# A change to a kernel

A Trainium2 kernel in raw Bass. Each change is traced through the code before it is run; then its result is given, and at the end why.

## The inputs

From the reference program:

~~~python
kernel_name = 'mk_audio_tower_d1_tok_audfeat512_r4_f71301'
~~~

The reference program's inputs, by name, type and shape:

~~~text
x: float32 [64, 750, 64]
L0_tok_weight: float32 [128, 192]
L0_tok_bias: float32 [1, 128]
L0_attn_f_in_proj: float32 [512, 128]
L0_attn_f_conv_w: float32 [256, 4]
L0_attn_f_conv_b: float32 [256]
L0_attn_f_x_proj: float32 [40, 256]
L0_attn_f_dt_w: float32 [256, 8]
L0_attn_f_dt_b: float32 [256]
L0_attn_f_A_log: float32 [256, 16]
L0_attn_f_Dv: float32 [256]
L0_attn_f_out_proj: float32 [128, 256]
L0_attn_b_in_proj: float32 [512, 128]
L0_attn_b_conv_w: float32 [256, 4]
L0_attn_b_conv_b: float32 [256]
L0_attn_b_x_proj: float32 [40, 256]
L0_attn_b_dt_w: float32 [256, 8]
L0_attn_b_dt_b: float32 [256]
L0_attn_b_A_log: float32 [256, 16]
L0_attn_b_Dv: float32 [256]
L0_attn_b_out_proj: float32 [128, 256]
L0_attn_ln_g: float32 [128]
L0_attn_ln_b: float32 [128]
L0_ffn_W: float32 [7, 160, 160]
L0_ffn_b: float32 [7, 160]
~~~

## The kernel

This version passes the check below. Parts that the changes do not touch are left out, as marked.

~~~python
from contextlib import ExitStack
import concourse.bass as bass
from concourse import mybir
F32 = mybir.dt.float32
BF16 = mybir.dt.bfloat16
ALU = mybir.AluOpType
ACT = mybir.ActivationFunctionType
SEQS, T, DM = 64, 250, 128
K2 = 96
DI, NS, RANK = 256, 16, 8
TAPS = 4
SC = 2
TC = SC * T
NCH = SEQS // SC
PHASES = 2 * NCH
TP, NT = 125, 4
PAD = TAPS - 1
TW = T + 2 * PAD
PAIRS = NS // 2
UNITS = 2 * PAIRS
TOTAL = PHASES * UNITS
RING = 5
HRING = 5
CRING = 3
WRING = 3
XR = 3 * 2 * NS + RANK
DT0 = 3 * 2 * NS
BANK = 512
LEAD = BANK - TC
EPS = 1e-5
EXP_SET = 6
SOFTPLUS_SET = 24
DA_AHEAD = 3
LAG = 3
CONV, GATES, XPROJ, DT, SOFTPLUS, BT, Y0, Y1, U0, U1, UT0, UT1, PARTS, GATED0, GATED1 = 0, 4, 5, 6, 7, 6, 8, 9, 9, 10, 12, 13, 7, 10, 11
YT = (2, 3)
TURN, TAIL0, TAIL1, TOKENS = (0, 11), (0, 13), (0, 15), (1, 15)
STATS_Z, POW_Z, NORM_Z = (0, 1), (0, 3), (0, 7)
ADD_Z, STATS_Q, POW_Q, NORM_Q = (1, 6), (1, 7), (1, 8), (1, 9)
RESIDUAL, STATS_OUT, POW_OUT, NORM_OUT, STORE = (1, 10), (1, 12), (1, 13), (1, 15), (1, 15)
W_ACT = {2: [(-2, 4), (-1, 4)], 4: [(0, 2), (1, 2), (2, 2), (3, 2)], 6: [(6, 3), (7, 2), (8, 3)], 7: [(9, 3), (10, 3), (11, 2)]}
W_POOL = {}
TURNED = sorted(list(W_ACT) + list(W_POOL))
def w_ops(table, m, k):
    found = []
    for r in sorted(table):
        for phase, at in ((m, k), (m + 1, k - UNITS)):
            done = 0
            for step, count in table[r]:
                if step == at and phase < PHASES:
                    found += [(phase, r, n) for n in range(done, done + count)]
                done += count
    return found
def w_before(table):
    found = []
    for r in sorted(table):
        done = 0
        for step, count in table[r]:
            if step < 0:
                found += [(0, r, n) for n in range(done, done + count)]
            done += count
    return found
def w_index(m, r):
    return m * len(TURNED) + TURNED.index(r)
def w_count(table, m, r):
    return m * len(table) + sorted(table).index(r) + 1
def b_products(n):
    m, k = divmod(n, UNITS)
    here = [j for j in range(k + 1) if j // 2 not in TURNED]
    return m * 2 * (PAIRS - len(TURNED)) + len(here)
def front_jobs(m):
    return [(CONV + 1, ("conv", m, 0)), (CONV + 3, ("conv", m, 1)), (GATES, ("gate", m, 0)), (GATES, ("gate", m, 1)),
            (XPROJ, ("xproj", m, 0)), (BT, ("bt", m, 0)), (DT, ("dt", m, 0)), (DT, ("dt", m, 1))]
def all_jobs():
# ... lines 75 to 87 left out
JOB = {j: n for n, j in enumerate(all_jobs())}
def bank_of(*j):
    return JOB[j] % 2
def filled_at(*j):
    return JOB[j] + 1
def drained_at(*j):
    return JOB[j] // 2 + 1
def audio_tower_kernel(nc, x_t, tok_w, tok_b, dirs, ln_g, ln_b, eye, eye3, minus_eye, out):
    with ExitStack() as ctx:
        def sb(name, shape, dt=F32):
            return ctx.enter_context(nc.sbuf_tensor(name, shape, dt))
        def sem(name):
            return ctx.enter_context(nc.semaphore(name))
        tokw = sb("tokw", [K2 + 1, 2, DM])
        lng = sb("lng", [TP, DM])
        lnb = sb("lnb", [TP, DM])
        ident = sb("ident", [128, 128])
        eyes = sb("eyes", [K2, 32])
        pick = sb("pick", [K2, NS, 128], BF16)
        inw = [sb(f"inw{d}", [128, DI]) for d in range(2)]
        convw = [sb(f"convw{d}", [128, TAPS, DI]) for d in range(2)]
        convb = sb("convb", [128, 2, 2])
        xpw = sb("xpw", [128, 2, 2, XR])
        dtw = sb("dtw", [XR, 2, DI])
        dtb = sb("dtb", [128, 2, 2])
        a_neg = sb("a_neg", [128, 2, 2, NS])
        dskip = sb("dskip", [128, 2, 2])
        skipw = sb("skipw", [128, 2, 2, 128])
# ... lines 116 to 130 left out
        delta = [sb(f"delta{j}", [128, 2, TC]) for j in range(2)]
        u = [sb(f"u{j}", [128, 2, TC]) for j in range(2)]
        ut = [sb(f"ut{j}", [TP, NT, DI]) for j in range(2)]
        bt = [sb(f"bt{j}", [TP, NT, NS]) for j in range(2)]
        w = [sb(f"w{j}", [TP, 2, NT, DI]) for j in range(WRING)]
        c_all = sb("c_all", [128, CRING, 2, TC])
        cwb = c_all[:].rearrange("p j n t -> p (j n t)")[:, 0:2 * TAPS * DI].rearrange("p (d k e) -> p d k e", d=2, k=TAPS)
        yts = [sb(f"yts{db}", [TP, NT * 128]) for db in range(2)]
        yg = [sb(f"yg{d}", [128, 2, TC]) for d in range(2)]
        dbl = [sb(f"dbl{j}", [XR, TC]) for j in range(2)]
        da = [sb(f"da{j}", [128, 2 * TC]) for j in range(RING)]
        h = [sb(f"hc{j}", [128, 2 * TC]) for j in range(HRING)]
        s = sb("s", [TP, NT, DM])
        out_sb = sb("out_sb", [TP, NT, DM])
        c_rows = [nc.dram_tensor(f"c_rows{j}", (NS, TC), F32, kind="Internal").ap() for j in range(2)]
        g_ps = [ctx.enter_context(nc.psum_tensor(f"g_ps{j}", [128, 2 * BANK], F32)) for j in range(2)]
        y_ps = [ctx.enter_context(nc.psum_tensor(f"y_ps{j}", [128, BANK], F32)) for j in range(2)]
        m_ps = [ctx.enter_context(nc.psum_tensor(f"m_ps{j}", [128, BANK], F32)) for j in range(2)]
        tokens_loaded = sem("tokens_loaded")
        loaded = sem("loaded")
        setup_dve = sem("setup_dve")
        setup_act = sem("setup_act")
        setup_pool = sem("setup_pool")
        x_loaded = sem("x_loaded")
        c_written = sem("c_written")
        c_ready = [sem(f"c_ready{j}") for j in range(CRING)]
        job_filled = sem("job_filled")
        drained = [sem(f"drained{j}") for j in range(2)]
        ln_step = [sem(f"ln_step{n}") for n in range(3)]
        ln_pow = [sem(f"ln_pow{n}") for n in range(3)]
        ln_ready = [sem(f"ln_ready{n}") for n in range(3)]
        z_ready = sem("z_ready")
        u_ready = sem("u_ready")
        part_step = sem("part_step")
        parts_ready = sem("parts_ready")
        w_act = sem("w_act")
        w_pool = sem("w_pool")
        b_filled = sem("b_filled")
        dbx_ready = sem("dbx_ready")
        da_ready = sem("da_ready")
        scanned = sem("scanned")
        hc_ready = sem("hc_ready")
        summed = sem("summed")
        yt_ready = sem("yt_ready")
        s_ready = sem("s_ready")
        q_ready = sem("q_ready")
        h1_step = sem("h1_step")
        h1_ready = sem("h1_ready")
        out_ready = sem("out_ready")
        out_stored = sem("out_stored")
        block = ctx.enter_context(nc.Block())
        out_v = out.rearrange("(c j p) n -> c p j n", j=NT, p=TP)
        x_v = x_t.rearrange("h p (c t) -> c p h t", t=TC)
        xiw = [h[d][:, 0:DI] for d in range(2)]
        first_loads = [(tokw[0:K2], tok_w.rearrange("h p n -> p h n")), (tokw[K2:K2 + 1, 1, :], tok_b), (ident[:], eye)]
        loads = []
        for d, (in_w, conv_w, conv_b, xproj_w, dt_w, dt_b, a_log, d_skip, out_w) in enumerate(dirs):
            loads += [(xiw[d], in_w[:, 0:DI]), (inw[d][:], in_w[:, DI:2 * DI]), (cwb[:, d], conv_w.partition_broadcast(128)), (convb[:, d], conv_b),
                      (xpw[:, d], xproj_w), (dtw[DT0:XR, d], dt_w), (dtb[:, d], dt_b), (a_neg[:, d], a_log),
                      (dskip[:, d], d_skip), (outw[:, d], out_w)]
        loads += [(eyes[:], eye3), (lng[:], ln_g.partition_broadcast(TP)), (lnb[:], ln_b.partition_broadcast(TP))]
        LOADED = 16 * len(loads)
        SETUP_DVE = 1 + RING + 1 + 1 + 2 * TAPS + 1 + 4
        def states(tile):
            return tile[:, 0:TC], tile[:, TC:2 * TC]
        def across(g):
            return g[:, LEAD:LEAD + 2 * TC]
        def upper(tile):
            return tile.bitcast(BF16).rearrange("p (t two) -> p t two", two=2)[:, :, 1]
        def wait_drained(eng, *j):
            eng.wait_ge(drained[bank_of(*j)], drained_at(*j))
        @block.sync
        def _(sp):
            sp.dma_start(xin[0:K2], x_v[0]).then_inc(x_loaded, 16)
            for dst, src in first_loads:
                sp.dma_start(dst, src).then_inc(tokens_loaded, 16)
            for dst, src in loads:
                sp.dma_start(dst, src).then_inc(loaded, 16)
            def fetch(c):
                sp.wait_ge(job_filled, filled_at("tokens", c - 1, 0))
                sp.dma_start(xin[0:K2], x_v[c]).then_inc(x_loaded, 16)
            def store(c):
                sp.wait_ge(out_ready, c + 1)
                sp.dma_start(out_v[c], out_sb[:]).then_inc(out_stored, 16)
            def write_c(m):
                wait_drained(sp, "xproj", m, 0)
                if m > 1:
                    sp.wait_ge(hc_ready, UNITS * (m - 1))
                sp.dma_start(c_rows[m % 2], dbl[m % 2][64 + NS:K2, :]).then_inc(c_written, 16)
            def spread_c(pair):
                m, r = divmod(pair, PAIRS)
                if r == 0:
                    sp.wait_ge(c_written, 16 * (m + 1))
                if pair >= CRING:
                    sp.wait_ge(hc_ready, 2 * (pair - CRING) + 2)
                rows = c_rows[m % 2][2 * r:2 * r + 2, :]
                sp.dma_start(c_all[:, pair % CRING], rows.partition_broadcast(128)).then_inc(c_ready[pair % CRING], 16)
            fetch(1)
            write_c(0)
            fetch(2)
            sp.wait_ge(setup_dve, SETUP_DVE)
            for pair in range(CRING):
                spread_c(pair)
            for m in range(PHASES):
                i, d = divmod(m, 2)
                for k in range(UNITS):
                    if i > 0 and (d, k) == STORE:
                        store(i - 1)
                    if k == XPROJ + 1 and m + 1 < PHASES:
                        write_c(m + 1)
                    pair = (UNITS * m + k - 3) // 2 + CRING
                    if k % 2 == 1 and CRING <= pair < PHASES * PAIRS:
                        spread_c(pair)
                    if (d, k) == TOKENS and i + 3 < NCH:
                        fetch(i + 3)
            store(NCH - 1)
            sp.wait_ge(out_stored, 16 * NCH)
        @block.tensor
        def _(pe):
            def bank(*j):
                if JOB[j] >= 2:
                    pe.wait_ge(drained[bank_of(*j)], drained_at(*j) - 1)
                return m_ps[bank_of(*j)]
            def turned(dst, src, rows, first=True, last=True):
                return pe.matmul(dst, src, ident[0:rows, 0:rows], start=first, stop=last, is_transpose=True,
                                 skip_group_check=True)
            def tokens(c):
                pe.wait_ge(x_loaded, 16 * (c + 1))
                m = bank("tokens", c, 0)
                for j in range(NT):
                    for half_k in range(2):
                        rows = K2 + half_k
                        mm = pe.matmul(m[0:TP, j * DM:(j + 1) * DM], xin[0:rows, half_k, j * TP:(j + 1) * TP],
                                       tokw[0:rows, half_k, :], start=half_k == 0, stop=half_k == 1)
                mm.then_inc(job_filled, 1)
            def turn(c):
                pe.wait_ge(z_ready, c + 1)
                m = bank("turn", c, 0)
                for j in range(NT):
                    mm = pe.transpose(m[:, j * TP:(j + 1) * TP], z[c % 3][:, j, :], ident[0:TP, 0:TP])
                mm.then_inc(job_filled, 1)
            def columns(m):
                return m[:, 0:TC].rearrange("p (s t) -> p s t", s=SC)
            def conv(p, db, part):
                d = p % 2
                if part == 0:
                    wait_drained(pe, "turn", p // 2, 0)
                m = bank("conv", p, db)
                for k in range(2 * part, 2 * part + 2):
                    moving = zt[:, :, k:k + T] if d == 0 else zt[:, :, TW - 1 - k:TW - 1 - k - T:-1]
                    mm = pe.matmul(columns(m), convw[d][:, k, db * 128:(db + 1) * 128], moving,
                                   start=k == 0, stop=k == TAPS - 1)
                if part == 1:
                    mm.then_inc(job_filled, 1)
            def gates(p, db):
                d = p % 2
                m = bank("gate", p, db)
                moving = zt[:, :, PAD:PAD + T] if d == 0 else zt[:, :, PAD + T - 1:PAD - 1:-1]
                pe.matmul(columns(m), inw[d][:, db * 128:(db + 1) * 128], moving,
                          start=True, stop=True).then_inc(job_filled, 1)
            def xproj(p):
                m = bank("xproj", p, 0)
                for db in range(2):
                    wait_drained(pe, "conv", p, db)
                    mm = pe.matmul(m[0:XR, 0:TC], xpw[:, p % 2, db, :], xc[p % 3][:, db, :],
                                   start=db == 0, stop=db == 1)
                mm.then_inc(job_filled, 1)
            def dt_proj(p, db):
                wait_drained(pe, "xproj", p, 0)
                m = bank("dt", p, db)
                pe.matmul(m[:, 0:TC], dtw[DT0:XR, p % 2, db * 128:(db + 1) * 128], dbl[p % 2][DT0:XR, :],
                          start=True, stop=True).then_inc(job_filled, 1)
            def turn_b(p):
                wait_drained(pe, "xproj", p, 0)
                m = bank("bt", p, 0)
                for j in range(NT):
                    mm = pe.matmul(m[0:TP, j * NS:(j + 1) * NS], dbl[p % 2][64:64 + NS, j * TP:(j + 1) * TP],
                                   ident[64:64 + NS, 64:64 + NS], start=True, stop=True, is_transpose=True, skip_group_check=True)
                mm.then_inc(job_filled, 1)
            def turn_u(p, db):
                pe.wait_ge(u_ready, 2 * p + db + 1)
                m = bank("ut", p, db)
                for j in range(NT):
                    mm = turned(m[0:TP, j * 128:(j + 1) * 128], u[p % 2][:, db, j * TP:(j + 1) * TP], 128)
                mm.then_inc(job_filled, 1)
            def y_back(p, db):
                m = bank("y", p, db)
                pe.matmul(m[:, 0:TC], skipw[:, p % 2, db, :], xc[p % 3][:, db, :], start=True, stop=False,
                          skip_group_check=True)
                pe.wait_ge(yt_ready, 2 * p + db + 1)
                for j in range(NT):
                    mm = turned(m[:, j * TP:(j + 1) * TP], yts[db][:, j * 128:(j + 1) * 128], TP, first=False,
                                last=j == NT - 1)
                mm.then_inc(job_filled, 1)
            def out_proj(c, part):
                for n in range(4):
                    wait_drained(pe, "y", 2 * c + n // 2, n % 2)
                m = bank("tail", c, part)
                for j in range(2):
                    at = (2 * part + j) * TP
                    for n in range(4):
                        mm = pe.matmul(m[0:TP, j * DM:(j + 1) * DM], yg[n // 2][:, n % 2, at:at + TP],
                                       outw[:, n // 2, n % 2, :], start=n == 0, stop=n == 3)
                mm.then_inc(job_filled, 1)
            def fill_g(n):
                p, k = divmod(n, UNITS)
                r, db = divmod(k, 2)
                if n >= 2:
                    pe.wait_ge(scanned, n - 1)
                g = g_ps[n % 2]
                if r in TURNED:
                    if r in W_ACT:
                        pe.wait_ge(w_act, w_count(W_ACT, p, r))
                    else:
                        pe.wait_ge(w_pool, w_count(W_POOL, p, r))
                    src = w[w_index(p, r) % WRING]
                    for e in range(2):
                        for j in range(NT):
                            at = LEAD + e * TC + j * TP
                            mm = turned(g[:, at:at + TP], src[:, e, j, db * 128:(db + 1) * 128], TP)
                    mm.then_inc(b_filled, 1)
                else:
                    pe.wait_ge(parts_ready, p + 1)
                    pe.matmul(g[:, LEAD:BANK], pick[:, 2 * r, :], upper(dbl[p % 2][0:K2, :]), start=True, stop=True)
                    pe.matmul(g[:, BANK:BANK + TC], pick[:, 2 * r + 1, :], upper(dbl[p % 2][0:K2, :]),
                              start=True, stop=True).then_inc(b_filled, 1)
            def add_up(n):
                p, k = divmod(n, UNITS)
                r, db = divmod(k, 2)
                if r == 0 and p > 0:
                    pe.wait_ge(yt_ready, 2 * (p - 1) + db + 1)
                pe.wait_ge(hc_ready, n + 1)
                for e in range(2):
                    for j in range(NT):
                        mm = turned(y_ps[db][0:TP, j * 128:(j + 1) * 128], states(h[n % HRING])[e][:, j * TP:(j + 1) * TP], 128,
                                    first=r == 0 and e == 0 and j == 0, last=r == PAIRS - 1 and e == 1)
                mm.then_inc(summed, 1)
            pe.wait_ge(tokens_loaded, 16 * len(first_loads))
            pe.wait_ge(setup_dve, 1)
            tokens(0)
            turn(0)
            pe.wait_ge(loaded, LOADED)
            pe.wait_ge(setup_dve, SETUP_DVE)
            for db in range(2):
                conv(0, db, 0)
                conv(0, db, 1)
            gates(0, 0)
            gates(0, 1)
            xproj(0)
            turn_b(0)
            dt_proj(0, 0)
            dt_proj(0, 1)
            turn_u(0, 0)
            turn_u(0, 1)
            tokens(1)
            fill_g(0)
            for m in range(PHASES):
                i, d = divmod(m, 2)
                front = m + 1 < PHASES
                for k in range(UNITS):
                    n = UNITS * m + k
                    if n + 1 < TOTAL:
                        fill_g(n + 1)
                    if front:
                        if CONV <= k < CONV + 4:
                            conv(m + 1, (k - CONV) // 2, (k - CONV) % 2)
                        if k == GATES:
                            gates(m + 1, 0)
                            gates(m + 1, 1)
                        if k == XPROJ:
                            xproj(m + 1)
                        if k == BT:
                            turn_b(m + 1)
                        if k == DT:
                            dt_proj(m + 1, 0)
# ... lines 406 to 408 left out
                    if m > 0 and k == Y1:
                        y_back(m - 1, 1)
                    if front:
                        if k == UT0:
                            turn_u(m + 1, 0)
# ... lines 414 to 432 left out
        def _(act):
            def bank(*j):
                act.wait_ge(job_filled, filled_at(*j))
                return m_ps[bank_of(*j)]
            def tokens(c):
                if c >= 3:
                    act.wait_ge(h1_ready, c - 2)
                m = bank("tokens", c, 0)
                act.activation(h0[c % 3][:].rearrange("p j n -> p (j n)"), m[0:TP, :],
                               ACT.Copy).then_inc(drained[bank_of("tokens", c, 0)], 1)
            def norm_z(c):
                act.wait_ge(ln_ready[0], c + 1)
                if c >= 3:
                    act.wait_ge(s_ready, c - 2)
                for j in range(NT):
                    op = act.activation(z[c % 3][:, j, :], h0[c % 3][:, j, :], ACT.Identity,
                                        bias=shift[:, 0, j:j + 1],
                                        scale=rstd[:, 0, j:j + 1])
                op.then_inc(z_ready, 1)
            def zt_copy(c):
                m = bank("turn", c, 0)
                act.activation(zt[:, :, PAD:PAD + T], m[:, 0:TC].rearrange("p (s t) -> p s t", s=SC),
                               ACT.Copy).then_inc(drained[bank_of("turn", c, 0)], 1)
            def silus(p):
                d = p % 2
                if p >= 3:
                    act.wait_ge(job_filled, filled_at("y", p - 3, 1))
                    act.wait_ge(u_ready, 2 * (p - 3) + 2)
                for db in range(2):
                    m = bank("conv", p, db)
                    act.activation(xc[p % 3][:, db, :], m[:, 0:TC], ACT.Silu,
                                   bias=convb[:, d, db:db + 1]).then_inc(drained[bank_of("conv", p, db)], 1)
            def gates(p, db):
                if p >= 3:
                    wait_drained(act, "y", p - 3, db)
                m = bank("gate", p, db)
                act.activation(gate[p % 3][:, db, :], m[:, 0:TC],
                               ACT.Silu).then_inc(drained[bank_of("gate", p, db)], 1)
            def xproj(p):
                if p > 1:
                    act.wait_ge(job_filled, filled_at("bt", p - 2, 0))
                    act.wait_ge(job_filled, filled_at("dt", p - 2, 1))
                    act.wait_ge(c_written, 16 * (p - 1))
                    act.wait_ge(b_filled, UNITS * (p - 1))
                m = bank("xproj", p, 0)
                act.activation(dbl[p % 2][:], m[0:XR, 0:TC], ACT.Copy).then_inc(drained[bank_of("xproj", p, 0)], 1)
            def softplus(p, db):
                if p > 1:
                    act.wait_ge(u_ready, 2 * (p - 2) + db + 1)
                m = bank("dt", p, db)
                act.activation(delta[p % 2][:, db, :], m[:, 0:TC], ACT.Softplus,
                               bias=dtb[:, p % 2, db:db + 1]).then_inc(drained[bank_of("dt", p, db)], 1)
            def bt_copy(p):
                if p > 1 and W_POOL:
                    act.wait_ge(w_pool, len(W_POOL) * (p - 1))
                m = bank("bt", p, 0)
                act.activation(bt[p % 2][:].rearrange("p j n -> p (j n)"), m[0:TP, 0:NT * NS],
                               ACT.Copy).then_inc(drained[bank_of("bt", p, 0)], 1)
            def ut_copy(p, db):
                m = bank("ut", p, db)
                act.activation(ut[p % 2][:, :, db * 128:(db + 1) * 128],
                               m[0:TP, :].rearrange("p (j e) -> p j e", j=NT),
                               ACT.Copy).then_inc(drained[bank_of("ut", p, db)], 1)
            def make_w(p, r, n):
                e, j = divmod(n, NT)
                if n == 0:
                    wait_drained(act, "bt", p, 0)
                    wait_drained(act, "ut", p, 1)
                    if w_index(p, r) >= WRING:
                        q, v = divmod(w_index(p, r) - WRING, len(TURNED))
                        act.wait_ge(b_filled, UNITS * q + 2 * TURNED[v] + 2)
                op = act.activation(w[w_index(p, r) % WRING][:, e, j, :], ut[p % 2][:, j, :], ACT.Copy,
                                    scale=bt[p % 2][:, j, 2 * r + e:2 * r + e + 1])
                if n == 2 * NT - 1:
                    op.then_inc(w_act, 1)
            def yt_copy(p, db):
                act.wait_ge(summed, UNITS * p + UNITS - 1 + db)
                if p > 0:
                    act.wait_ge(job_filled, filled_at("y", p - 1, db))
                act.activation(yts[db][:], y_ps[db][0:TP, :], ACT.Copy).then_inc(yt_ready, 1)
            def out_half(c, part):
                if c > 0:
                    act.wait_ge(out_ready, c)
                m = bank("tail", c, part)
                act.activation(s[:, 2 * part:2 * part + 2, :].rearrange("p j n -> p (j n)"), m[0:TP, 0:2 * DM],
                               ACT.Copy, scale=0.5).then_inc(drained[bank_of("tail", c, part)], 1)
            def norm_q(c):
                act.wait_ge(ln_ready[1], c + 1)
                for j in range(NT):
                    op = act.activation(s[:, j, :], s[:, j, :], ACT.Identity, bias=shift[:, 1, j:j + 1],
                                        scale=rstd[:, 1, j:j + 1])
                op.then_inc(q_ready, 1)
            def norm_out(c):
                if c > 0:
                    act.wait_ge(out_stored, 16 * c)
                act.wait_ge(ln_ready[2], c + 1)
                for j in range(NT):
                    op = act.activation(out_sb[:, j, :], s[:, j, :], ACT.Identity, bias=shift[:, 2, j:j + 1],
                                        scale=gain[:, j:j + 1])
                op.then_inc(out_ready, 1)
            def load_set(which):
                act.add_instruction(mybir.InstLoadActFuncSet(name=nc.get_next_instruction_name(),
                                                             act_func_set_id=which, ins=[], outs=[]))
            def decay(n):
                p, k = divmod(n, UNITS)
                r, db = divmod(k, 2)
                if r == 0:
                    wait_drained(act, "dt", p, db)
                if n >= RING:
                    act.wait_ge(scanned, n - (RING - 1))
                steps = delta[p % 2][:, db, :].rearrange("p (s t) -> p s t", s=SC)[:, :, 1:T]
                for j in range(2):
                    op = act.activation(states(da[n % RING])[j].rearrange("p (s t) -> p s t", s=SC)[:, :, 1:T], steps, ACT.Exp,
                                        scale=a_neg[:, p % 2, db, 2 * r + j:2 * r + j + 1])
                op.then_inc(da_ready, 1)
            tokens(0)
            norm_z(0)
            act.wait_ge(loaded, LOADED)
            act.activation(a_neg[:], a_neg[:], ACT.Exp).then_inc(setup_act, 1)
            act.wait_ge(setup_dve, 2)
            zt_copy(0)
            silus(0)
            gates(0, 0)
            gates(0, 1)
            xproj(0)
            bt_copy(0)
            load_set(SOFTPLUS_SET)
            softplus(0, 0)
            softplus(0, 1)
            load_set(EXP_SET)
            act.wait_ge(setup_dve, SETUP_DVE)
            for n in range(DA_AHEAD):
                decay(n)
            ut_copy(0, 0)
            ut_copy(0, 1)
            tokens(1)
            for op in w_before(W_ACT):
                make_w(*op)
            for m in range(PHASES):
                i, d = divmod(m, 2)
                front = m + 1 < PHASES
                for k in range(UNITS):
                    n = UNITS * m + k
                    if n + DA_AHEAD < TOTAL:
                        decay(n + DA_AHEAD)
                    if m > 0 and k in YT:
                        yt_copy(m - 1, YT.index(k))
                    if front:
                        if k == GATES:
                            silus(m + 1)
                            gates(m + 1, 0)
                            gates(m + 1, 1)
                            load_set(EXP_SET)
                        if k == XPROJ:
                            xproj(m + 1)
                        if k == BT:
                            bt_copy(m + 1)
                        if k == SOFTPLUS:
                            load_set(SOFTPLUS_SET)
                            softplus(m + 1, 0)
                            softplus(m + 1, 1)
                            load_set(EXP_SET)
                    if i + 1 < NCH and (d, k) == NORM_Z:
                        norm_z(i + 1)
                    if front:
                        if k == UT0:
                            ut_copy(m + 1, 0)
                        if k == UT1:
                            ut_copy(m + 1, 1)
                    if i + 1 < NCH and (d, k) == TURN:
                        zt_copy(i + 1)
                    if i > 0 and (d, k) == TAIL0:
                        out_half(i - 1, 0)
                    if i > 0 and (d, k) == TAIL1:
                        out_half(i - 1, 1)
                    for op in w_ops(W_ACT, m, k):
                        make_w(*op)
                    if i + 2 < NCH and (d, k) == TOKENS:
                        tokens(i + 2)
                    if i > 0 and (d, k) == NORM_Q:
                        norm_q(i - 1)
                    if i > 0 and (d, k) == NORM_OUT:
                        norm_out(i - 1)
            yt_copy(PHASES - 1, 0)
            yt_copy(PHASES - 1, 1)
            out_half(NCH - 1, 0)
            out_half(NCH - 1, 1)
            norm_q(NCH - 1)
            norm_out(NCH - 1)
        @block.gpsimd
        def _(pool):
            pool.memset(half[:], -0.5).then_inc(setup_pool, 1)
            pool.wait_ge(loaded, LOADED)
            def spread(row):
                return row[:].unsqueeze(1).broadcast_to([TP, NT, DM])
            def power(n, c):
                pool.wait_ge(ln_step[n], 2 * c + 2)
                pool.tensor_scalar(minus_mean[:, n, :], meanvar[:, n, :, 0], -1.0, None, ALU.mult)
                pool.tensor_scalar(vareps[:, n, :], meanvar[:, n, :, 1], EPS, None, ALU.add).then_inc(ln_pow[n], 1)
                pool.wait_ge(ln_pow[n], 2 * c + 1)
                pool.tensor_tensor(rstd[:, n, :], vareps[:, n, :], half[:], ALU.pow).then_inc(ln_pow[n], 1)
                pool.wait_ge(ln_pow[n], 2 * c + 2)
                if n == 2:
                    pool.tensor_scalar(gain[:], rstd[:, n, :], 1.0, None, ALU.add)
                pool.tensor_tensor(shift[:, n, :], minus_mean[:, n, :], rstd[:, n, :],
                                   ALU.mult).then_inc(ln_ready[n], 1)
            def split_mid(p):
                wait_drained(pool, "xproj", p, 0)
                src = dbl[p % 2][0:64, :]
                pool.tensor_tensor(src, src, upper(src), ALU.subtract).then_inc(part_step, 1)
            def split_low(p):
                pool.wait_ge(part_step, p + 1)
                src = dbl[p % 2][0:32, :]
                pool.tensor_tensor(src, src, upper(src), ALU.subtract).then_inc(parts_ready, 1)
            def make_u(p, db):
                wait_drained(pool, "dt", p, db)
                if p > 1:
                    pool.wait_ge(dbx_ready, b_products(UNITS * (p - 1) - 1))
                    pool.wait_ge(job_filled, filled_at("ut", p - 2, db))
                pool.tensor_tensor(u[p % 2][:, db, :], delta[p % 2][:, db, :], xc[p % 3][:, db, :],
                                   ALU.mult).then_inc(u_ready, 1)
            def make_w(p, r, n):
                if n == 0:
                    wait_drained(pool, "bt", p, 0)
                    wait_drained(pool, "ut", p, 0)
                    wait_drained(pool, "ut", p, 1)
                    if w_index(p, r) >= WRING:
                        q, v = divmod(w_index(p, r) - WRING, len(TURNED))
                        pool.wait_ge(b_filled, UNITS * q + 2 * TURNED[v] + 2)
                b_cols = bt[p % 2][:, :, 2 * r + n:2 * r + n + 1].broadcast_to([TP, NT, DI])
                op = pool.tensor_tensor(w[w_index(p, r) % WRING][:, n], ut[p % 2][:], b_cols, ALU.mult)
                if n == 1:
                    op.then_inc(w_pool, 1)
            def times_c(n):
                pair = n // 2
                pool.wait_ge(c_ready[pair % CRING], 16 * (pair // CRING + 1))
                pool.wait_ge(scanned, n + 1)
                hc = h[n % HRING][:]
                pool.tensor_tensor(hc, hc, c_all[:, pair % CRING].rearrange("p n t -> p (n t)"), ALU.mult).then_inc(hc_ready, 1)
            def add_z(c):
                wait_drained(pool, "tail", c, 0)
                wait_drained(pool, "tail", c, 1)
                pool.tensor_tensor(s[:], s[:], z[c % 3][:], ALU.add).then_inc(s_ready, 1)
            def residual(c):
                pool.wait_ge(q_ready, c + 1)
                pool.tensor_tensor(s[:], s[:], spread(lng), ALU.mult).then_inc(h1_step, 1)
                pool.wait_ge(h1_step, 2 * c + 1)
                pool.tensor_tensor(s[:], s[:], spread(lnb), ALU.add).then_inc(h1_step, 1)
                pool.wait_ge(h1_step, 2 * c + 2)
                pool.tensor_tensor(s[:], s[:], h0[c % 3][:], ALU.add).then_inc(h1_ready, 1)
            pool.wait_ge(setup_pool, 1)
            power(0, 0)
            make_u(0, 0)
            make_u(0, 1)
            split_mid(0)
            split_low(0)
            for op in w_before(W_POOL):
                make_w(*op)
            for m in range(PHASES):
                i, d = divmod(m, 2)
                front = m + 1 < PHASES
                for k in range(UNITS):
                    n = UNITS * m + k
                    if n > 0:
                        times_c(n - 1)
                    for op in w_ops(W_POOL, m, k):
                        make_w(*op)
                    if front and k == PARTS:
                        split_mid(m + 1)
                    if front and k == PARTS + 1:
                        split_low(m + 1)
                    if front and k == U0:
                        make_u(m + 1, 0)
                    if front and k == U1:
                        make_u(m + 1, 1)
                    if i + 1 < NCH and (d, k) == POW_Z:
                        power(0, i + 1)
                    if i > 0:
                        if (d, k) == ADD_Z:
                            add_z(i - 1)
                        if (d, k) == POW_Q:
                            power(1, i - 1)
                        if (d, k) == RESIDUAL:
# ... lines 716 to 724 left out
        def _(dve):
            dve.memset(xin[K2:K2 + 1, :, :], 1.0).then_inc(setup_dve, 1)
            dve.memset(zt[:], 0.0).then_inc(setup_dve, 1)
            for j in range(RING):
                dve.memset(da[j][:], 0.0).then_inc(setup_dve, 1)
            def statistics(n, src, c):
                for j in range(NT):
                    op = dve.bn_stats(stats[:, n, j, :], src[:, j, :])
                op.then_inc(ln_step[n], 1)
                dve.wait_ge(ln_step[n], 2 * c + 1)
                for j in range(NT):
                    op = dve.bn_aggr(meanvar[:, n, j, :], stats[:, n, j, :])
                op.then_inc(ln_step[n], 1)
            def times_b(n):
                p, k = divmod(n, UNITS)
                r, db = divmod(k, 2)
                dve.wait_ge(u_ready, 2 * p + db + 1)
                dve.wait_ge(b_filled, n + 1)
                g = across(g_ps[n % 2]).rearrange("p (n t) -> p n t", n=2)
                dve.tensor_tensor(g, u[p % 2][:, db, :].unsqueeze(1).broadcast_to([128, 2, TC]), g,
                                  ALU.mult).then_inc(dbx_ready, 1)
            def scan(n):
                p, k = divmod(n, UNITS)
                dve.wait_ge(da_ready, n + 1)
                if n >= HRING:
                    dve.wait_ge(summed, n - (HRING - 1))
                if k // 2 in TURNED:
                    dve.wait_ge(b_filled, n + 1)
                else:
                    dve.wait_ge(dbx_ready, b_products(n))
                dve.tensor_tensor_scan(h[n % HRING][:], da[n % RING][:], across(g_ps[n % 2]), 0.0,
                                       ALU.mult, ALU.add).then_inc(scanned, 1)
            def gated(p, db):
                d = p % 2
                wait_drained(dve, "gate", p, db)
                dve.wait_ge(job_filled, filled_at("y", p, db))
                if p > 1:
                    dve.wait_ge(job_filled, filled_at("tail", p // 2 - 1, 1))
                dst = yg[d][:, db, :].rearrange("p (s t) -> p s t", s=SC)
                dst = dst if d == 0 else dst[:, :, ::-1]
                y = m_ps[bank_of("y", p, db)][:, 0:TC]
                dve.tensor_tensor(dst, gate[p % 3][:, db, :].rearrange("p (s t) -> p s t", s=SC),
                                  y.rearrange("p (s t) -> p s t", s=SC),
                                  ALU.mult).then_inc(drained[bank_of("y", p, db)], 1)
            wait_drained(dve, "tokens", 0, 0)
            statistics(0, h0[0], 0)
            dve.wait_ge(loaded, LOADED)
            dve.tensor_copy(pick[:], eyes[:, 0:NS].unsqueeze(2).broadcast_to([K2, NS, 128])).then_inc(setup_dve, 1)
            for d in range(2):
                for k in range(TAPS):
                    dve.tensor_tensor(convw[d][:, k, :], xiw[d], cwb[:, d, k, :],
                                      ALU.mult).then_inc(setup_dve, 1)
                for db in range(2):
                    dve.tensor_scalar(skipw[:, d, db, :], ident[:], dskip[:, d, db:db + 1], None,
                                      ALU.mult).then_inc(setup_dve, 1)
            dve.wait_ge(setup_act, 1)
            dve.tensor_scalar(a_neg[:], a_neg[:], -1.0, None, ALU.mult).then_inc(setup_dve, 1)
            for m in range(PHASES):
                i, d = divmod(m, 2)
                for k in range(UNITS):
                    n = UNITS * m + k
                    if m > 0 and k in (GATED0, GATED1):
                        gated(m - 1, 0 if k == GATED0 else 1)
                    if (k // 2) not in TURNED:
                        times_b(n)
                    scan(n)
                    if i + 1 < NCH and (d, k) == STATS_Z:
                        wait_drained(dve, "tokens", i + 1, 0)
                        dve.wait_ge(z_ready, i + 1)
                        statistics(0, h0[(i + 1) % 3], i + 1)
                    if i > 0 and (d, k) == STATS_Q:
                        dve.wait_ge(s_ready, i)
                        if i > 1:
                            dve.wait_ge(q_ready, i - 1)
                        statistics(1, s, i - 1)
                    if i > 0 and (d, k) == STATS_OUT:
                        dve.wait_ge(h1_ready, i)
                        if i > 1:
                            dve.wait_ge(out_ready, i - 1)
                        statistics(2, s, i - 1)
            gated(PHASES - 1, 0)
            gated(PHASES - 1, 1)
            for n, ready in ((1, s_ready), (2, h1_ready)):
                dve.wait_ge(ready, NCH)
                dve.wait_ge((q_ready, out_ready)[n - 1], NCH - 1)
                statistics(n, s, NCH - 1)
def kernel(x, L0_tok_weight, L0_tok_bias, L0_attn_ln_g, L0_attn_ln_b, L0_ffn_W, L0_ffn_b, **attn):
    import numpy as np
    import concourse.bacc as bacc
    from concourse.bass_utils import run_bass_kernel_spmd
    nc = bacc.Bacc("TRN2", target_bir_lowering=False, num_devices=1)
    arrays = {}
    def given(name, a):
        arrays[name] = np.ascontiguousarray(a)
        return nc.dram_tensor(name, arrays[name].shape, mybir.dt.from_np(arrays[name].dtype), kind="ExternalInput").ap()
    def halves(a):
        return np.moveaxis(np.asarray(a).reshape(2, 128, *np.asarray(a).shape[1:]), 0, 1)
# ... lines 822 to 826 left out
    for d in "fb":
        w = {k[len("L0_attn_f_"):]: np.asarray(v) for k, v in attn.items() if k.startswith(f"L0_attn_{d}_")}
        dt_rows, bc_rows = w["x_proj"][:RANK], w["x_proj"][RANK:]
        rows = np.concatenate([bc_rows, bc_rows, bc_rows, dt_rows])
        dirs.append((given(f"{d}_in_w", w["in_proj"].T), given(f"{d}_conv_w", w["conv_w"].T),
                     given(f"{d}_conv_b", halves(w["conv_b"])), given(f"{d}_xproj_w", halves(rows.T)),
                     given(f"{d}_dt_w", w["dt_w"].T), given(f"{d}_dt_b", halves(w["dt_b"])),
                     given(f"{d}_a_log", halves(w["A_log"])), given(f"{d}_d_skip", halves(w["Dv"])),
                     given(f"{d}_out_w", halves(w["out_proj"].T))))
    ln_g, ln_b = given("ln_g", L0_attn_ln_g), given("ln_b", L0_attn_ln_b)
    eye = given("eye", np.eye(128, dtype=np.float32))
    eye3 = given("eye3", np.tile(np.eye(32, dtype=np.float32), (3, 1)))
# ... lines 839 to 843 left out
    out = nc.dram_tensor("out", (SEQS * T, DM), F32, kind="ExternalOutput").ap()
    audio_tower_kernel(nc, x_t, tok_w, tok_b, dirs, ln_g, ln_b, eye, eye3, minus_eye, out)
    r = run_bass_kernel_spmd(nc, [arrays], core_ids=[0])
    return r.results[0]["out"].reshape(SEQS, T, DM)
~~~

## The check

Each version is built for the chip and then run in the instruction-level simulator with its race detector on. The run must end, and the outputs must be finite and agree with the reference within bounds. A version can fail by a data race, a semaphore race, a deadlock, NaN or inf, wrong values, a read of memory that it has not written, or a refusal by the build. The simulator fills memory that was never written with NaN and refuses most reads of bytes that still belong to an earlier tile.

## Change 1, to the kernel above

~~~diff
--- before.py
+++ after.py
@@ -35,10 +35,10 @@
 CONV, GATES, XPROJ, DT, SOFTPLUS, BT, Y0, Y1, U0, U1, UT0, UT1, PARTS, GATED0, GATED1 = 0, 4, 5, 6, 7, 6, 8, 9, 9, 10, 12, 13, 7, 10, 11
 YT = (2, 3)
 TURN, TAIL0, TAIL1, TOKENS = (0, 11), (0, 13), (0, 15), (1, 15)
-STATS_Z, POW_Z, NORM_Z = (0, 1), (0, 3), (0, 7)
-ADD_Z, STATS_Q, POW_Q, NORM_Q = (1, 6), (1, 7), (1, 8), (1, 9)
+STATS_Z, POW_Z, NORM_Z = (0, 2), (0, 4), (0, 7)
+ADD_Z, STATS_Q, POW_Q, NORM_Q = (1, 4), (1, 7), (1, 8), (1, 9)
 RESIDUAL, STATS_OUT, POW_OUT, NORM_OUT, STORE = (1, 10), (1, 12), (1, 13), (1, 15), (1, 15)
-W_ACT = {2: [(-2, 4), (-1, 4)], 4: [(0, 2), (1, 2), (2, 2), (3, 2)], 6: [(6, 3), (7, 2), (8, 3)], 7: [(9, 3), (10, 3), (11, 2)]}
+W_ACT = {2: [(-2, 4), (-1, 4)], 4: [(0, 2), (1, 2), (2, 2), (4, 2)], 6: [(6, 3), (7, 2), (8, 3)], 7: [(9, 2), (10, 2), (11, 2), (12, 2)]}
 W_POOL = {}
 TURNED = sorted(list(W_ACT) + list(W_POOL))
 def w_ops(table, m, k):
@@ -147,7 +147,7 @@
         y_ps = [ctx.enter_context(nc.psum_tensor(f"y_ps{j}", [128, BANK], F32)) for j in range(2)]
         m_ps = [ctx.enter_context(nc.psum_tensor(f"m_ps{j}", [128, BANK], F32)) for j in range(2)]
         tokens_loaded = sem("tokens_loaded")
-        loaded = sem("loaded")
+        loaded = [sem(f"loaded{d}") for d in range(2)]
         setup_dve = sem("setup_dve")
         setup_act = sem("setup_act")
         setup_pool = sem("setup_pool")
@@ -183,14 +183,18 @@
         x_v = x_t.rearrange("h p (c t) -> c p h t", t=TC)
         xiw = [h[d][:, 0:DI] for d in range(2)]
         first_loads = [(tokw[0:K2], tok_w.rearrange("h p n -> p h n")), (tokw[K2:K2 + 1, 1, :], tok_b), (ident[:], eye)]
-        loads = []
+        loads = [[], []]
         for d, (in_w, conv_w, conv_b, xproj_w, dt_w, dt_b, a_log, d_skip, out_w) in enumerate(dirs):
-            loads += [(xiw[d], in_w[:, 0:DI]), (inw[d][:], in_w[:, DI:2 * DI]), (cwb[:, d], conv_w.partition_broadcast(128)), (convb[:, d], conv_b),
+            loads[d] += [(xiw[d], in_w[:, 0:DI]), (inw[d][:], in_w[:, DI:2 * DI]), (cwb[:, d], conv_w.partition_broadcast(128)), (convb[:, d], conv_b),
                       (xpw[:, d], xproj_w), (dtw[DT0:XR, d], dt_w), (dtb[:, d], dt_b), (a_neg[:, d], a_log),
                       (dskip[:, d], d_skip), (outw[:, d], out_w)]
-        loads += [(eyes[:], eye3), (lng[:], ln_g.partition_broadcast(TP)), (lnb[:], ln_b.partition_broadcast(TP))]
-        LOADED = 16 * len(loads)
-        SETUP_DVE = 1 + RING + 1 + 1 + 2 * TAPS + 1 + 4
+        loads[0] += [(eyes[:], eye3)]
+        loads[1] += [(lng[:], ln_g.partition_broadcast(TP)), (lnb[:], ln_b.partition_broadcast(TP))]
+        LOADED = [16 * len(loads[d]) for d in range(2)]
+        SETUP_FIRST = 1 + 1 + RING
+        SETUP_DIR = TAPS + 2 + 1
+        SETUP_F = SETUP_FIRST + 1 + SETUP_DIR
+        SETUP_DVE = SETUP_F + SETUP_DIR
         def states(tile):
             return tile[:, 0:TC], tile[:, TC:2 * TC]
         def across(g):
@@ -204,8 +208,9 @@
             sp.dma_start(xin[0:K2], x_v[0]).then_inc(x_loaded, 16)
             for dst, src in first_loads:
                 sp.dma_start(dst, src).then_inc(tokens_loaded, 16)
-            for dst, src in loads:
-                sp.dma_start(dst, src).then_inc(loaded, 16)
+            for d in range(2):
+                for dst, src in loads[d]:
+                    sp.dma_start(dst, src).then_inc(loaded[d], 16)
             def fetch(c):
                 sp.wait_ge(job_filled, filled_at("tokens", c - 1, 0))
                 sp.dma_start(xin[0:K2], x_v[c]).then_inc(x_loaded, 16)
@@ -369,8 +374,8 @@
             pe.wait_ge(setup_dve, 1)
             tokens(0)
             turn(0)
-            pe.wait_ge(loaded, LOADED)
-            pe.wait_ge(setup_dve, SETUP_DVE)
+            pe.wait_ge(loaded[0], LOADED[0])
+            pe.wait_ge(setup_dve, SETUP_F)
             for db in range(2):
                 conv(0, db, 0)
                 conv(0, db, 1)
@@ -380,10 +385,12 @@
             turn_b(0)
             dt_proj(0, 0)
             dt_proj(0, 1)
+            fill_g(0)
             turn_u(0, 0)
             turn_u(0, 1)
             tokens(1)
-            fill_g(0)
+            pe.wait_ge(loaded[1], LOADED[1])
+            pe.wait_ge(setup_dve, SETUP_DVE)
             for m in range(PHASES):
                 i, d = divmod(m, 2)
                 front = m + 1 < PHASES
@@ -538,6 +545,8 @@
                 r, db = divmod(k, 2)
                 if r == 0:
                     wait_drained(act, "dt", p, db)
+                if n == UNITS:
+                    act.wait_ge(setup_dve, SETUP_DVE)
                 if n >= RING:
                     act.wait_ge(scanned, n - (RING - 1))
                 steps = delta[p % 2][:, db, :].rearrange("p (s t) -> p s t", s=SC)[:, :, 1:T]
@@ -547,10 +556,10 @@
                 op.then_inc(da_ready, 1)
             tokens(0)
             norm_z(0)
-            act.wait_ge(loaded, LOADED)
-            act.activation(a_neg[:], a_neg[:], ACT.Exp).then_inc(setup_act, 1)
             act.wait_ge(setup_dve, 2)
             zt_copy(0)
+            act.wait_ge(loaded[0], LOADED[0])
+            act.activation(a_neg[:, 0], a_neg[:, 0], ACT.Exp).then_inc(setup_act, 1)
             silus(0)
             gates(0, 0)
             gates(0, 1)
@@ -560,9 +569,11 @@
             softplus(0, 0)
             softplus(0, 1)
             load_set(EXP_SET)
-            act.wait_ge(setup_dve, SETUP_DVE)
+            act.wait_ge(setup_dve, SETUP_F)
             for n in range(DA_AHEAD):
                 decay(n)
+            act.wait_ge(loaded[1], LOADED[1])
+            act.activation(a_neg[:, 1], a_neg[:, 1], ACT.Exp).then_inc(setup_act, 1)
             ut_copy(0, 0)
             ut_copy(0, 1)
             tokens(1)
@@ -580,6 +591,8 @@
                     if front:
                         if k == GATES:
                             silus(m + 1)
+                            for op in w_ops(W_ACT, m, k):
+                                make_w(*op)
                             gates(m + 1, 0)
                             gates(m + 1, 1)
                             load_set(EXP_SET)
@@ -594,6 +607,9 @@
                             load_set(EXP_SET)
                     if i + 1 < NCH and (d, k) == NORM_Z:
                         norm_z(i + 1)
+                    if k != GATES or not front:
+                        for op in w_ops(W_ACT, m, k):
+                            make_w(*op)
                     if front:
                         if k == UT0:
                             ut_copy(m + 1, 0)
@@ -605,8 +621,6 @@
                         out_half(i - 1, 0)
                     if i > 0 and (d, k) == TAIL1:
                         out_half(i - 1, 1)
-                    for op in w_ops(W_ACT, m, k):
-                        make_w(*op)
                     if i + 2 < NCH and (d, k) == TOKENS:
                         tokens(i + 2)
                     if i > 0 and (d, k) == NORM_Q:
@@ -622,7 +636,6 @@
         @block.gpsimd
         def _(pool):
             pool.memset(half[:], -0.5).then_inc(setup_pool, 1)
-            pool.wait_ge(loaded, LOADED)
             def spread(row):
                 return row[:].unsqueeze(1).broadcast_to([TP, NT, DM])
             def power(n, c):
@@ -674,6 +687,8 @@
                 wait_drained(pool, "tail", c, 1)
                 pool.tensor_tensor(s[:], s[:], z[c % 3][:], ALU.add).then_inc(s_ready, 1)
             def residual(c):
+                if c == 0:
+                    pool.wait_ge(loaded[1], LOADED[1])
                 pool.wait_ge(q_ready, c + 1)
                 pool.tensor_tensor(s[:], s[:], spread(lng), ALU.mult).then_inc(h1_step, 1)
                 pool.wait_ge(h1_step, 2 * c + 1)
@@ -682,10 +697,10 @@
                 pool.tensor_tensor(s[:], s[:], h0[c % 3][:], ALU.add).then_inc(h1_ready, 1)
             pool.wait_ge(setup_pool, 1)
             power(0, 0)
+            split_mid(0)
+            split_low(0)
             make_u(0, 0)
             make_u(0, 1)
-            split_mid(0)
-            split_low(0)
             for op in w_before(W_POOL):
                 make_w(*op)
             for m in range(PHASES):
@@ -768,26 +783,30 @@
                                   ALU.mult).then_inc(drained[bank_of("y", p, db)], 1)
             wait_drained(dve, "tokens", 0, 0)
             statistics(0, h0[0], 0)
-            dve.wait_ge(loaded, LOADED)
+            dve.wait_ge(loaded[0], LOADED[0])
             dve.tensor_copy(pick[:], eyes[:, 0:NS].unsqueeze(2).broadcast_to([K2, NS, 128])).then_inc(setup_dve, 1)
             for d in range(2):
+                dve.wait_ge(loaded[d], LOADED[d])
                 for k in range(TAPS):
                     dve.tensor_tensor(convw[d][:, k, :], xiw[d], cwb[:, d, k, :],
                                       ALU.mult).then_inc(setup_dve, 1)
                 for db in range(2):
                     dve.tensor_scalar(skipw[:, d, db, :], ident[:], dskip[:, d, db:db + 1], None,
                                       ALU.mult).then_inc(setup_dve, 1)
-            dve.wait_ge(setup_act, 1)
-            dve.tensor_scalar(a_neg[:], a_neg[:], -1.0, None, ALU.mult).then_inc(setup_dve, 1)
+                if d == 0:
+                    dve.wait_ge(setup_act, 1)
+                    dve.tensor_scalar(a_neg[:, 0], a_neg[:, 0], -1.0, None, ALU.mult).then_inc(setup_dve, 1)
+            def negate_second():
+                dve.wait_ge(setup_act, 2)
+                dve.tensor_scalar(a_neg[:, 1], a_neg[:, 1], -1.0, None, ALU.mult).then_inc(setup_dve, 1)
             for m in range(PHASES):
                 i, d = divmod(m, 2)
                 for k in range(UNITS):
                     n = UNITS * m + k
+                    if (k // 2) not in TURNED:
+                        times_b(n)
                     if m > 0 and k in (GATED0, GATED1):
                         gated(m - 1, 0 if k == GATED0 else 1)
-                    if (k // 2) not in TURNED:
-                        times_b(n)
-                    scan(n)
                     if i + 1 < NCH and (d, k) == STATS_Z:
                         wait_drained(dve, "tokens", i + 1, 0)
                         dve.wait_ge(z_ready, i + 1)
@@ -797,6 +816,9 @@
                         if i > 1:
                             dve.wait_ge(q_ready, i - 1)
                         statistics(1, s, i - 1)
+                    scan(n)
+                    if n == 1:
+                        negate_second()
                     if i > 0 and (d, k) == STATS_OUT:
                         dve.wait_ge(h1_ready, i)
                         if i > 1:
~~~

### Trace

1. The diff in order.
 - Schedule constants: `STATS_Z`, `POW_Z` and `ADD_Z` move; `W_ACT` rows 4 and 7 are respread.
 - `loaded` becomes two semaphores. `loads` splits by direction, with `eyes` in group 0 and `lng`, `lnb` in group 1. `SETUP_FIRST`, `SETUP_DIR`, `SETUP_F` are new and `SETUP_DVE` is recomputed.
 - SP: two load loops.
 - PE: waits `loaded[0]` and `SETUP_F` before conv; `fill_g(0)` moves ahead of `turn_u`; waits `loaded[1]` and `SETUP_DVE` before the main loop.
 - ACT: `decay(UNITS)` waits `SETUP_DVE`; `a_neg` exp splits in two; `zt_copy(0)` moves ahead of the loads wait; `make_w` moves in the loop.
 - Pool: loses the `loaded` wait, `residual(0)` gains one, and the splits precede `make_u`.
 - DVE: per-direction setup, `negate_second` after `scan(1)`, `times_b` before `gated`, and statistics before `scan`.

2. W tables. Row 4 has 2+2+2+2 = 8 pieces and row 7 has 2+2+2+2 = 8 at k = 9 to 12. `make_w` increments at `n == 2 * NT - 1` = 7, so each row still gives one `w_act`. Row 4 ends at k=4, and PE needs it in `fill_g(8)`, issued at k=7. Row 7 ends at k=12, and `fill_g(14)` is issued at k=13. At k = `GATES` with a front, the pieces are emitted inside that branch; otherwise by `if k != GATES or not front`. Each is emitted exactly once.

3. Counts on `setup_dve`. The memsets give 1 (xin), 1 (zt) and 5 (da), so 7 = `SETUP_FIRST`. `pick` makes 8. Direction 0 adds 4 convw, 2 skipw and the negation of `a_neg[:, 0]`: 15 = `SETUP_F`. Direction 1 before the loop adds 4 + 2, so 21. `negate_second` makes 22 = `SETUP_DVE`. The total agrees with the constant, but increment 22 comes only from inside the DVE main loop.

4. Loads. Does each early reader hold the right group? PE's conv, gates, xproj and dt use direction 0 weights, and PE waits `loaded[0]`. `pick` reads `eyes`, which is in group 0. DVE's `convw[1]` reads `xiw[1]` = `h[1]` and `cwb[:, 1]` after `dve.wait_ge(loaded[d], LOADED[d])` with d=1. ACT's biases `convb` and `dtb` at d=0 are in group 0. `ident` is read by DVE after `wait_drained(dve, "tokens", 0, 0)`, which follows PE's `tokens_loaded` wait. All are covered. Each load semaphore is awaited only at its full total, so DMA completion order within a group does not matter.

5. `a_neg`. ACT writes `[:, 0]` after `loaded[0]` and increments `setup_act` to 1; DVE waits 1 and negates; ACT's decays 0..2 wait for 15. `[:, 1]` is a different slice, written after `loaded[1]`, and DVE waits `setup_act` 2. Its first use, `decay(16)`, has `act.wait_ge(setup_dve, SETUP_DVE)`. These accesses are ordered.

6. Pool prologue. `power(0, 0)` needs `ln_step[0]` 2 and the `half` wait. `split_mid(0)` waits for the xproj drain and rewrites `dbl[0][0:64]`, while `turn_b` reads rows 64..79 and dt reads from row 96: disjoint. `split_low` waits `part_step` 1. `fill_g(0)` on PE waits `parts_ready` 1, which Pool reaches without needing `turn_u`. No cycle here: `fill_g(0)` proceeds and `b_filled` becomes 1.

7. Who releases PE into its loop? The lines are:
 `pe.wait_ge(loaded[1], LOADED[1])`
 `pe.wait_ge(setup_dve, SETUP_DVE)`
 `for m in range(PHASES):`
 PE needs `setup_dve` >= 22. Until then it has issued only `fill_g(0)`; `fill_g(1)` is the loop's n=0 call, `fill_g(n + 1)`.

8. DVE by hand. After setup, `setup_dve` = 21.
 - n=0: r = 0 is not in `TURNED` = [2, 4, 6, 7], so `times_b(0)` waits `u_ready` 1 and `b_filled` 1. Both arrive. `scan(0)` waits `da_ready` 1 and `dbx_ready` 1; both arrive. `scanned` = 1. (0, 0) is not `STATS_Z`.
 - n=1: k // 2 = 0 is again not turned. `times_b(1)` executes `dve.wait_ge(b_filled, n + 1)`, so it needs `b_filled` >= 2.
 - `scan(1)` and `if n == 1: negate_second()` stand behind it in the DVE stream.

9. Can anything else raise either semaphore? `b_filled` is incremented only in `fill_g`, on PE; the second increment belongs to `fill_g(1)`, behind the wait for 22. `setup_dve` is incremented only on DVE, and its 22nd is behind `b_filled` 2. PE therefore waits for DVE's `negate_second`, and DVE waits for PE's `fill_g(1)`. The cycle has no dependence on timing. PE lines 406 to 408 and 414 to 432 are left out, but the former lie inside that loop after the wait, and the latter follow `turn_u(m + 1, 0)` there; neither can run before the blocked wait.

10. What do the others do meanwhile? SP also waits `setup_dve` 22 before `spread_c`, so `c_ready` stays 0 and Pool stops in `times_c(0)`. ACT gets through its prologue, then `decay(3)`, `decay(4)` and `decay(5)` (needing `scanned` 1), and stops at `decay(6)`, which needs `scanned` 2. Every engine stalls.

11. Could a race appear before the stall? `scan(0)` writes `h[0]`, whose DMA was awaited by `loaded[0]` and whose other reader, `convw[0]`, is covered by the wait for `da_ready` 1: ACT issues `decay(0)` only after its wait for `setup_dve` 15. `decay(5)` rewrites `da[0]` only after `scanned` 1. `times_b(0)` writes `g_ps[0]` after `b_filled` 1, and PE does not touch it again. `cwb` shares bytes with `c_all`, but no `spread_c` has run. `zt_copy(0)` waits `setup_dve` 2, after the zt memset. Nothing unordered is met on this short path.

12. Later places, briefly. Moving statistics before `scan` and `times_b` before `gated` would matter only after n=1, which is never passed. The cycle in steps 7 to 9 occurs on every schedule and ranks first. The forecast is a hang: PE at `setup_dve` 22 with the value at 21, DVE at `b_filled` 2 with the value at 1.

Verdict before the run: it deadlocks (chance of passing: 2 in 100).

### Result

The version deadlocked.

~~~text
DeadlockException: Deadlock detected!
simulate(): machine quiescent with 18 timeline(s) still parked — deadlock:
  core 0 I-1564: parked on SemWait { wait: SyncWait { sync_type: semaphore, id: 103, ant_name: Some("setup_dve"), wait_mode: sem_ge_imm, wait_value: Some(22), wait_reg: None }, receive_overhead_ns: 12 }
  core 0 I-23319: parked on SemWait { wait: SyncWait { sync_type: semaphore, id: 132, ant_name: Some("scanned"), wait_mode: sem_ge_imm, wait_value: Some(2), wait_reg: None }, receive_overhead_ns: 8 }
  core 0 I-32637: parked on SemWait { wait: SyncWait { sync_type: semaphore, id: 108, ant_name: Some("c_ready0"), wait_mode: sem_ge_imm, wait_value: Some(16), wait_reg: None }, receive_overhead_ns: 8 }
[cut]
~~~

## Trying a fix

Steps 7 to 9 of the trace found this fault. I-1564 is parked on `setup_dve` 22, and I-23319 on `scanned` 2; I-32637, on `c_ready0` 16, follows. The message is cut before DVE's `b_filled` wait. PE needs only the 21 increments that finish `convw[1]` and `skipw`, never `a_neg`, so its wait alone should shrink.

~~~diff
--- before.py
+++ after.py
@@ -391,5 +391,5 @@
             tokens(1)
             pe.wait_ge(loaded[1], LOADED[1])
-            pe.wait_ge(setup_dve, SETUP_DVE)
+            pe.wait_ge(setup_dve, SETUP_DVE - 1)
             for m in range(PHASES):
                 i, d = divmod(m, 2)
~~~

At 21 PE enters its loop, `fill_g(1)` raises `b_filled` to 2, `scan(1)` runs and `negate_second` gives 22. That increment is ordered after PE's wait, so it does not race. SP and `decay(16)` keep 22, which `scan(1)` does not need. The remaining risk is a fault in the moved statistics, `gated` or `make_w` calls, or in left-out PE lines; the printed waits show no second cycle, so a pass is likely. Chance of passing: 87 in 100.

The patched version passed the check.

The run confirms that a PE wait for 21 breaks the cycle, and that the printed and left-out orders after n=1 are clean in the simulator; the patched version was not run on a chip. The patch cures the fault and gives up no overlap and no part of the change. SP may keep its wait for 22. The moved statistics, `gated` and `make_w` calls passed together, so none is proven alone.

## Why change 1 failed

The deciding rule is in the code: a semaphore cannot reach a value whose increment stands behind the waiter. The earlier kernel negated all of `a_neg` before the DVE loop, so its total was reached without any PE instruction that stands behind PE's wait for it; of PE it needed only the earlier `tokens(0)`. A chip would hang too, since the Trainium skill's debugging page names unsatisfiable semaphore waits as a cause of hangs; not run.

The trace in hindsight. The forecast of a hang was right, and steps 7 to 9 decided it. Recounted, `setup_dve` goes 7, 8, 15, 21, 22 as step 3 says. Step 10 agrees with the message: `decay(6)` waits `scanned` 6 - 4 = 2, and Pool waits `c_ready0` 16. Step 9 placed the left-out PE lines inside or after the blocked loop, and the verdict does not rest on their content. The first result left open the orders beyond n=1; the patched version, with the same moved statistics and `make_w`, shows them clean in the simulator.

To carry over. When a setup increment is moved into an engine's main loop, check every wait for the full total: a waiter that must feed that loop before the increment must not wait for it. It can wait for a smaller count that still covers every write it reads and every setup access to bytes it overwrites, as here, or its wait can stand after the instructions that feed the loop, if those do not need what it guards.
